# A change to a kernel

A Trainium2 kernel in raw Bass. Each change is traced through the code before it is run; then its result is given, and at the end why.

## The inputs

From the reference program:

~~~python
kernel_name = 'mk_decoder_preln_d1_seqx_r4_1f12a7'
~~~

The reference program's inputs, by name, type and shape:

~~~text
x: float32 [4, 1024, 256]
ctx_1024: float32 [4, 77, 256]
itok_BxS_1_4095: int32 [4, 1024]
L0_attn_in_proj_w: float32 [1024, 256]
L0_attn_conv_w: float32 [512, 1, 4]
L0_attn_x_proj_w: float32 [96, 512]
L0_attn_dt_proj_w: float32 [512, 64]
L0_attn_dt_proj_b: float32 [512]
L0_attn_A_log: float32 [512, 16]
L0_attn_D: float32 [512]
L0_attn_out_proj_w: float32 [256, 512]
L0_xattn_Wq: float32 [256, 256]
L0_xattn_bq: float32 [256]
L0_xattn_Wk: float32 [256, 256]
L0_xattn_bk: float32 [256]
L0_xattn_Wv: float32 [256, 256]
L0_xattn_bv: float32 [256]
L0_xattn_Wo: float32 [256, 256]
L0_xattn_bo: float32 [256]
L0_ffn_gate_w: float32 [8, 256]
L0_ffn_gate_up_w: float32 [8, 2048, 256]
L0_ffn_down_w: float32 [8, 256, 1024]
~~~

## The kernel

This version passes the check below. Parts that the changes do not touch are left out, as marked.

~~~python
import numpy as np
import concourse.bass as bass
from concourse import mybir
from collections import namedtuple
from contextlib import ExitStack
F32, BF16, I32, U32 = mybir.dt.float32, mybir.dt.bfloat16, mybir.dt.int32, mybir.dt.uint32
ACT = mybir.ActivationFunctionType
ALU = mybir.AluOpType
AXX = mybir.AxisListType.X
P = 128
BANK = 512
EPS = 1e-5
EXP_LIMIT = 30.0
EXP_LN = "natural_log_exp_and_others"
SILU = "silu_and_others"
PAIRS, SINGLES = 31, 9
STEPS = PAIRS + SINGLES
# ... lines 18 to 21 left out
NSLOTS = 8 * 4096 + 2 * P * 40
# ... lines 23 to 91 left out
Parts = namedtuple("Parts", "load_constants keep_chunks pool_program act_program dve_program pe_program first last")
def mamba_phase(nc, place, ident, x, in_w, conv_w, xproj_w, dtproj_w, dtproj_b, a_log, d_vec, out_w, ident_c, c_rows_dram, x1, attention):
    NB, T, DM = x.shape
    ED, KC = conv_w.shape
    N = a_log.shape[1]
    R = dtproj_w.shape[0]
    KD = DM // P
    KE = ED // P
    CT = BANK
    TI = CT // P
    HALVES = T // CT
    NCH = NB * HALVES
    STEPS = N * KE
    TOTAL = NCH * STEPS
    ONE_ROW, C0, B0 = R, R + 32, R + 32 + N
    A_RING, BXT, HC = 6, 3, 4
    AHEAD, LAG = 4, 5
    TAIL = KC - 1
    G = 4
    NG = N // G
    xv = x.rearrange("b (c i p) d -> (b c) p i d", p=P, i=TI)
    x1v = x1.rearrange("b (c i p) d -> (b c) p i d", p=P, i=TI)
    with ExitStack() as ctx:
        def sem(name):
            return ctx.enter_context(nc.semaphore(name))
        w_in = place("m_w_in", [P, KD, 2 * ED])
        w_x = place("m_w_x", [P, KE, P])
        w_dt = place("m_w_dt", [R + 1, ED])
        w_out = place("m_w_out", [P, KE, DM])
        wconv = place("m_wconv", [P, KE, KC])
        negA = place("m_negA", [P, KE, N])
        dvec = place("m_dvec", [P, KE])
        diag = place("m_diag", [P, KE, P])
        xd_bias = place("m_xd_bias", [P, 1])
        x_in = place("m_x_in", [P, TI, DM])
        x_res = place("m_x_res", [P, TI, DM])
        stats = place("m_stats", [P, TI, 6])
        mv = place("m_mv", [P, TI, 2])
        rstd = place("m_rstd", [P, TI])
        nmean = place("m_nmean", [P, TI])
        xnT = place("m_xnT", [P, KD, CT])
        xc = place("m_xc", [P, KE, CT])
        tail = place("m_tail", [P, KE, TAIL])
        tail_sum = place("m_tail_sum", [P, KE, TAIL])
        tail_tmp = place("m_tail_tmp", [P, KE, TAIL])
        xd_rows = place("m_xd_rows", [P, CT])
        bT = place("m_bT", [P, 2, TI, N])
        delta = [place(f"m_delta{n}", [P, KE, CT]) for n in range(2)]
        uT = [place(f"m_uT{n}", [P, TI, ED]) for n in range(2)]
        zT = [place(f"m_zT{n}", [P, TI, ED]) for n in range(2)]
        ygT = place("m_ygT", [P, KE, CT])
        u = place("m_u", [P, KE, CT])
        bxT = place("m_bxT", [P, BXT, TI, ED])
        a_ring = place("m_a_ring", [P, A_RING, CT])
        h_ring = place("m_h_ring", [P, 2, KE, CT])
        hc_ring = place("m_hc_ring", [P, HC, 2, CT])
        carry = place("m_carry", [P, N, KE])
        c_bc = place("m_c_bc", [P, N, CT])
        ps = ctx.enter_context(nc.psum_tensor("m_ps", [P, 8, BANK], F32))
        parts = attention(sem, ident, ps)
        Y, BX, J = 0, 4, 6
        x_loaded, w_in_loaded, consts = sem("m_x_loaded"), sem("m_w_in_loaded"), sem("m_consts")
        res_loaded, x1_stored = sem("m_res_loaded"), sem("m_x1_stored")
        blank, blanked, diag_ready = sem("m_blank"), sem("m_blanked"), sem("m_diag_ready")
        negA_ready = sem("m_negA_ready")
        ln_step, log_done, rstd_ready, xn_ready = sem("m_ln_step"), sem("m_log_done"), sem("m_rstd_ready"), sem("m_xn_ready")
        xt_done, in_done, z_done = sem("m_xt_done"), sem("m_in_done"), sem("m_z_done")
        yt_done, xp_done, bt_done = sem("m_yt_done"), sem("m_xp_done"), sem("m_bt_done")
        dt_done, ut_done, out_done = sem("m_dt_done"), sem("m_ut_done"), sem("m_out_done")
        emptied = [sem("m_emptied0"), sem("m_emptied1")]
        conv_step, tail_step, tail_added = sem("m_conv_step"), sem("m_tail_step"), sem("m_tail_added")
# ... lines 163 to 168 stand in the diff
        d_done, gated = sem("m_d_done"), sem("m_gated")
        N_CONST = 16 * 9
        LN = 2 * TI + 2
        bank_of = {"XT": (0, 1), "IN": (0, 1, 0, 1), "YT": (0, 0, 0, 0), "Z": (1, 0, 1, 0), "XP": (1,), "BT": (0,),
                   "DT": (1, 0, 1, 0), "UT": (1, 0, 1, 0), "OUT": (1, 0)}
        LN_AT = (51, 52, 53, 54)
        AGGR_AT = 60
        EPS_AT = 60
        RSTD_AT = 62
        APPLY_AT = 63
# ... lines 179 to 181 left out
        CONV_AT = (8, 9, 10, 11, 13, 14, 15, 16, 17, 18, 19, 20, 21, 23, 23, 24)
        D_AT = (7, 11, 15, 19)
        YT_AT = (21, 22, 23, 24)
        SILU_AT = 25
        Z_AT = (25, 26, 59, 61)
        XP_AT = 27
# ... lines 188 to 192 left out
        XT_OUT_AT = (2, 2)
# ... lines 194 to 199 left out
        BOUND_AT = (34, 35, 39, 40)
        DT_OUT_AT = (37, 38, 42, 43)
        EXP_AT = (35, 36, 40, 41)
        LN1_AT = (36, 37, 41, 42)
        fill_at = {"XT": XT_AT, "IN": IN_AT, "YT": YT_AT, "Z": Z_AT, "XP": (XP_AT,), "BT": (BT_AT,), "DT": DT_AT,
                   "UT": UT_AT, "OUT": OUT_AT}
# ... lines 206 to 227 stand in the diff
                attend(g)
        block = ctx.enter_context(nc.Block())
        @block.sync
        def _(sp):
            sp.dma_start(x_in[:], xv[0]).then_inc(x_loaded, 16)
            sp.dma_start(ident[:], ident_c).then_inc(w_in_loaded, 16)
            sp.dma_start(w_in[:], in_w.rearrange("(c p) e -> p c e", p=P)).then_inc(w_in_loaded, 16)
            xw = xproj_w.rearrange("(c p) f -> p c f", p=P)
            for dst, src in [(wconv[:], conv_w.rearrange("(c p) k -> p c k", p=P)),
                             (w_x[:, :, 0:R], xw[:, :, 0:R]),
                             (w_x[:, :, C0:C0 + N], xw[:, :, R + N:R + 2 * N]),
                             (w_x[:, :, B0:B0 + N], xw[:, :, R:R + N]),
                             (w_dt[0:R, :], dtproj_w), (w_dt[R:R + 1, :], dtproj_b),
                             (negA[:], a_log.rearrange("(c p) n -> p c n", p=P)), (dvec[:], d_vec),
                             (w_out[:], out_w.rearrange("(c p) d -> p c d", p=P))]:
                sp.dma_start(dst, src).then_inc(consts, 16)
            def c_rows(h):
                return c_rows_dram[(h + 1) // HALVES, :, ((h + 1) % HALVES) * CT:((h + 1) % HALVES + 1) * CT]
            def load_c(h, g):
                if h >= 0:
                    sp.wait_ge(hc_done, (STEPS * h + (g + 1) * G * KE) // 2)
                src = c_rows(h)[g * G:(g + 1) * G, :]
                sp.dma_start(c_bc[:, g * G:(g + 1) * G, :],
                             src.unsqueeze(0).to_broadcast([P, G, CT])).then_inc(cb_loaded[g], 16)
            for h in range(-1, NCH + 1):
                has_p, has_e = h + 1 < NCH, h - 1 >= 0
                if h + 2 < NCH:
                    sp.wait_ge(xt_done, KD * (h + 2))
                    sp.dma_start(x_in[:], xv[h + 2]).then_inc(x_loaded, 16)
                if h == NCH - 1:
                    sp.wait_ge(z_done, TI * NCH)
                    sp.wait_ge(ut_done, KE * NCH)
                    sp.wait_ge(dt_done, KE * NCH)
                    sp.wait_ge(a_ready, STEPS * (NCH - 1))
                    sp.wait_ge(bxT_ready, STEPS * (NCH - 1))
# ... lines 263 to 268 left out
                if has_p:
                    wait_emptied(sp, "XP", h + 1)
                    sp.dma_start(c_rows(h), xd_rows[C0:C0 + N, :]).then_inc(c_stored, 16)
                    sp.wait_ge(c_stored, 16 * (h + 2))
# ... lines 273 to 278 left out
                if has_p:
                    load_c(h, NG - 1)
            sp.wait_ge(x1_stored, 16 * NCH)
            parts.keep_chunks(sp)
        @block.gpsimd
        def _(pool):
            p = nc.gpsimd
            p.memset(w_x[:, :, R:C0], 0.0).then_inc(blank, 1)
            p.memset(xd_bias[:], 0.0).then_inc(blank, 1)
            pool.wait_ge(blank, 2)
            p.memset(xd_bias[ONE_ROW:ONE_ROW + 1, :], 1.0).then_inc(blanked, 1)
            pool.wait_ge(blanked, 1)
            def tail_sums(c):
                n = 5 * (c // HALVES)
                def w(k, width):
                    return wconv[:, :, k:k + 1].to_broadcast([P, KE, width])
                wait_emptied(pool, "IN", c - 1, KE - 1)
                wait_emptied(pool, "IN", c - 1, KE - 2)
                p.tensor_tensor(tail_sum[:], tail[:], w(0, TAIL), ALU.mult).then_inc(tail_step, 1)
                for k in range(1, TAIL):
                    some = TAIL - k
                    if k > 1:
                        pool.wait_ge(tail_step, n + 2 * k - 1)
                    p.tensor_tensor(tail_tmp[:, :, 0:some], tail[:, :, k:TAIL], w(k, some), ALU.mult).then_inc(tail_step, 1)
                    pool.wait_ge(tail_step, n + 2 * k)
                    p.tensor_tensor(tail_sum[:, :, 0:some], tail_sum[:, :, 0:some], tail_tmp[:, :, 0:some],
                                    ALU.add).then_inc(tail_step, 1)
            def pair(k):
                s = 2 * k
                c, n, e = s // STEPS, s % STEPS // KE, s % KE
                if e == 0 and n % G == 0:
                    pool.wait_ge(cb_loaded[n // G], 16 * (c + 1))
                pool.wait_ge(scan_done, s + 2)
                if c % HALVES == 0 and e + 2 == KE:
                    p.tensor_copy(carry[:, n, :], h_ring[:, n % 2, :, CT - 1]).then_inc(carried, 1)
                if k >= HC:
# ... lines 315 to 333 stand in the diff
                        pool.wait_ge(tail_step, 5 * (c // HALVES) + 5)
                        wait_emptied(pool, "IN", c, KE - 1)
                        wait_emptied(pool, "IN", c, KE - 2)
# ... lines 337 to 344 stand in the diff
        @block.scalar
        def _(act):
            a = nc.scalar
            def emptying(kind, c, i, done, count, out, **kw):
                act.wait_ge(done, count)
                empties(a.activation(out, kw.pop("src", bank(kind, c, i)), kw.pop("func", ACT.Copy), **kw), kind, c, i)
            def a_step(k):
                c, n, e = k // STEPS, k % STEPS // KE, k % KE
                if n == 0:
                    wait_emptied(act, "DT", c, e)
                if k >= A_RING:
                    act.wait_ge(scan_done, k - A_RING + 1)
                a.activation(a_ring[:, k % A_RING, :], delta[c % 2][:, e, :], ACT.Exp,
                             scale=negA[:, e, n:n + 1]).then_inc(a_ready, 1)
            def scale_u(k):
                c, n, i = k // STEPS, k % STEPS // KE, k % KE
                row = k // KE
                if n == 0 and i == 0:
                    wait_emptied(act, "UT", c, KE - 1)
                    wait_emptied(act, "UT", c, KE - 2)
                    wait_emptied(act, "BT", c)
                if i == 0 and row >= BXT:
                    act.wait_ge(bx_done, KE * (row - BXT) + KE)
                a.activation(bxT[:, row % BXT, i, :], uT[c % 2][:, i, :], ACT.Copy,
                             scale=bT[:, c % 2, i, n:n + 1]).then_inc(bxT_ready, 1)
            def softplus_exp(c, e):
                act.wait_ge(bounded, KE * c + e + 1)
                a.activation(delta[c % 2][:, e, :], delta[c % 2][:, e, :], ACT.Exp).then_inc(exp_done, 1)
# ... lines 373 to 436 stand in the diff
                        if s == LN1_AT[e]:
                            softplus_ln(c, e)
                    for e in range(KE):
# ... lines 440 to 447 stand in the diff
        def _(dve):
            v = nc.vector
            def scan(k):
                c, n, e = k // STEPS, k % STEPS // KE, k % KE
                row = k // KE
                dve.wait_ge(a_ready, k + 1)
                dve.wait_ge(bx_done, k + 1)
                if k >= 2 * KE:
                    dve.wait_ge(hc_done, (k - 2 * KE) // 2 + 1)
                    gone = row - 2
                    if e == 0 and gone // N % HALVES == 0:
                        dve.wait_ge(carried, gone // (N * HALVES) * N + gone % N + 1)
                initial = carry[:, n, e:e + 1] if c % HALVES else 0.0
                if c % HALVES and e == 0:
# ... lines 462 to 512 stand in the diff
                                conv(c, e, k)
                    for i in range(TI):
                        if s == Z_OUT_AT[i]:
                            dve.wait_ge(z_done, TI * c + i + 1)
                            if i == 0 and c >= 2:
                                dve.wait_ge(yt_done, KE * (c - 1))
# ... lines 519 to 533 stand in the diff
                            dve.wait_ge(out_done, 2 * (h - 1) + i + 1)
                            dve.wait_ge(res_loaded, 16 * h)
                            r = x_res[:, 2 * i:2 * i + 2, :]
                            empties(v.tensor_tensor(r, bank("OUT", h - 1, i).rearrange("p (i d) -> p i d", d=DM), r,
                                                    ALU.add), "OUT", h - 1, i)
            slots(slot, parts.dve_program(dve))
        @block.tensor
# ... lines 541 to 547 stand in the diff
                for i in range(TI):
                    last = t.transpose(out[:, i * P:(i + 1) * P], src(i), ident[:])
                last.then_inc(done, 1)
            def bx(k):
                row, e = k // KE, k % KE
                if e == 0:
# ... lines 554 to 556 left out
                turned(ps[:, BX + k % 2, :], lambda i: bxT[:, row % BXT, i, e * P:(e + 1) * P], bx_done)
            def y(k):
                c, n, e = k // STEPS, k % STEPS // KE, k % KE
                pe.wait_ge(hc_done, k // 2 + 1)
                for i in range(TI):
                    if n == 0 and e == 0 and c > 0:
                        pe.wait_ge(gated, TI * (c - 1) + i + 1)
                    last = t.matmul(ps[:, Y + i, e * P:(e + 1) * P], hc_ring[:, k // 2 % HC, e % 2, i * P:(i + 1) * P],
                                    ident[:], is_transpose=True, start=(n == 0 and e == 0), stop=(n == N - 1),
                                    skip_group_check=True)
                last.then_inc(y_done, 1)
            def d_term(c, e):
                if c == 0 and e == 0:
                    pe.wait_ge(diag_ready, KE)
                for i in range(TI):
# ... lines 572 to 579 stand in the diff
                    base = STEPS * h
                    if s < LAG:
                        if base + s - LAG >= 0:
                            y(base + s - LAG)
                    elif s in (7, 8):
                        y(base + 2 * s - 14)
                        y(base + 2 * s - 13)
                    elif s > 8:
                        y(base + s - LAG)
                if has_s:
                    for e in range(KE):
# ... lines 591 to 614 stand in the diff
                            if e == 0:
                                pe.wait_ge(gated, TI * h)
                            turned(begin("YT", h - 1, e), lambda j: zT[(h - 1) % 2][:, j, e * P:(e + 1) * P], yt_done)
                if has_p:
# ... lines 619 to 647 stand in the diff
                            if s == OUT_AT[i // 2] + 2 * (i % 2) + k // 2:
                                if i == 0 and k == 0:
                                    wait_emptied(pe, "YT", h - 1, KE - 1)
                                if i % 2 == 0 and k == 0:
                                    begin("OUT", h - 1, i // 2)
                                last = t.matmul(bank("OUT", h - 1, i // 2)[:, i % 2 * DM:(i % 2 + 1) * DM],
                                                ygT[:, k, i * P:(i + 1) * P], w_out[:, k, :], start=(k == 0),
                                                stop=(k == KE - 1))
                                if i % 2 == 1 and k == KE - 1:
                                    last.then_inc(out_done, 1)
            pe.wait_ge(w_in_loaded, 32)
            turn = parts.pe_program(pe)
            def attend(g):
                if g == ATTEND_AT[0, 6][0]:
                    pe.wait_ge(scan_done, TOTAL)
                if g == -1:
                    pe.wait_ge(gated, TI * NCH)
                if g == 0:
                    for n in range(2):
                        pe.wait_ge(emptied[n], fills[n])
                turn(g)
            slots(slot, attend)
def attention_parts(nc, place, weights, sem, ident, ps, experts, x1, ctx_t, pos, wq, wk, wv, wo, bq, bk, bv, bo, head_mask_c, v_mask_c,
                    inv_freq_c, gate_w, rank_c, route_c, rec_c, blank_c, steps_c, x2, xn2, spare, slots, tables):
    NBR, T, DM = x1.shape
    M = ctx_t.shape[1] // NBR
    NH, HD, E = 16, 16, gate_w.shape[1]
    HP = NH // 2
    KD = DM // P
    CH = BANK
    TI = CH // P
    NC = NBR * T // CH
    CB = T // CH
    HM = HP // 2 * M
# ... lines 682 to 684 left out
    REP = 3
# ... lines 686 to 695 left out
    TOTAL = HT * NC
    HALVES = 2 * NC
    FIRST = -2 * HT
# ... lines 699 to 703 left out
    X_RING = 5
# ... lines 705 to 718 left out
    xn, xnT = place("t_xn", [P, TI, DM]), place("t_xnT", [P, KD, CH])
# ... lines 720 to 727 left out
    lg, cand, where, both, upto = (place(f"t_{n}", [P, E, TI]) for n in ("lg", "cand", "where", "both", "upto"))
# ... lines 729 to 739 left out
    S_BANK, J_BANK, O_BANK, T_BANK = 0, 4, 5, 6
    angle_consts, k_consts, consts = sem("t_angle_consts"), sem("t_k_consts"), sem("t_consts")
# ... lines 742 to 744 left out
    x_loaded = sem("t_x_loaded")
    ln1, log1, rstd1_ready, xn_ready = sem("t_ln1"), sem("t_log1"), sem("t_rstd1_ready"), sem("t_xn_ready")
    ln2, log2, rstd2_ready, xn2_ready = sem("t_ln2"), sem("t_log2"), sem("t_rstd2_ready"), sem("t_xn2_ready")
    nmr2_ready = sem("t_nmr2_ready")
    xt_done, q_done, qt_done = sem("t_xt_done"), sem("t_q_done"), sem("t_qt_done")
    out_done, nt_done, lg_done = sem("t_out_done"), sem("t_nt_done"), sem("t_lg_done")
    emptied = sem("t_emptied")
# ... lines 752 to 758 left out
    blanked, zeroed, tabled = sem("t_blanked"), sem("t_zeroed"), sem("t_tabled")
    x2_stored, xn2_kept = sem("t_x2_stored"), sem("t_xn2_kept")
    V_FILLS = NBR * UNITS // 2
    N_ANGLE, N_K, N_CONST = 16 * 2, 16 * (3 + REP * KD), 16 * 12
    LN, ROPE = 2 * TI + 1, 6
# ... lines 764 to 769 left out
    nth = {job: n for n, job in enumerate(job for g in range(FIRST, TOTAL) for job in jobs(g))}
    C5, C6, C7 = NC - 3, NC - 2, NC - 1
    nth["RK", C5, 0] = len(nth)
    def wait_emptied(eng, kind, c, i=0):
        eng.wait_ge(emptied, nth[kind, c, i] + 1)
# ... lines 775 to 801 left out
    def late_bank(kind, c, i=0):
        return ps[:, (J_BANK, T_BANK + 1)[LATE[kind, c, i][0]], :]
    def wait_late(eng, kind, c, i=0):
        b, n = LATE[kind, c, i]
        eng.wait_ge(late[b], n + 1)
    def late_emptied(ins, kind, c, i=0):
        ins.then_inc(late[LATE[kind, c, i][0]], 1)
# ... lines 809 to 812 left out
    def load_x(sp, c):
        if c:
            sp.wait_ge(x_loaded, 16 * c)
        sp.dma_start(xa[c % X_RING][:], x1c[c]).then_inc(x_loaded, 16)
    def load_constants(sp):
        load_x(sp, 0)
        for loaded, pairs in (
# ... lines 820 to 832 left out
            for dst, src in pairs:
                sp.dma_start(dst, src).then_inc(loaded, 16)
# ... lines 835 to 895 left out
    def pool_program(pool):
# ... lines 897 to 905 left out
        def normalise(g):
            pool.wait_ge(recip_done, g + 1)
            tt(probs_of(g), probs_of(g), rtotal[:, g % 2, :].unsqueeze(2).to_broadcast([P, HP, M]),
               ALU.mult).then_inc(norm_done, 1)
        def half(t, n):
            return t[:].rearrange("p i (h d) -> p i h d", d=HD)[:, :, :, n * HD // 2:(n + 1) * HD // 2]
        def rope(c, k):
# ... lines 913 to 922 left out
            ins = (lambda: tt(rope_a[:], half(q_in, 0), table(cos_t), ALU.mult),
# ... lines 924 to 988 left out
    def act_program(act):
        a = nc.scalar
        def root(rstd, chain, log, c, ready):
            act.wait_ge(chain, LN * c + LN)
            a.activation(rstd[:], rstd[:], ACT.Ln).then_inc(log, 1)
            act.wait_ge(log, c + 1)
            a.activation(rstd[:], rstd[:], ACT.Exp, scale=-0.5).then_inc(ready, 1)
        def apply(c, out, nmr, rstd, nmr_ready, ready):
            act.wait_ge(nmr_ready, c + 1)
            for i in range(TI):
                a.activation(out[:, i, :], xa[c % X_RING][:, i, :], ACT.Identity, bias=nmr[:, i:i + 1],
                             scale=rstd[:, i:i + 1]).then_inc(ready, 1)
        def exps(g):
# ... lines 1002 to 1005 left out
            src, dst = scores_of(g), probs_of(g)
# ... lines 1007 to 1010 left out
        def turned(h, u):
            k, n = UNITS * h + u, ROWS[u]
            act.wait_ge(tr_done, k + 1)
            if k >= T_RING:
                act.wait_ge(pv_done, k - T_RING + 1)
            a.activation(pT[0:n, k % T_RING, :], ps[0:n, T_BANK + k % 2, :], ACT.Copy).then_inc(tr_evac, 1)
# ... lines 1017 to 1148 left out
        def measure(c, i, st, chain):
            v.bn_stats(st[:, i, :], xa[c % X_RING][:, i, :]).then_inc(chain, 1)
        def spread(c, st, mv, rstd, chain):
            for i in range(TI):
                dve.wait_ge(chain, LN * c + i + 1)
                v.bn_aggr(mv[:, i, :], st[:, i, :]).then_inc(chain, 1)
            dve.wait_ge(chain, LN * c + 2 * TI)
            v.tensor_scalar(rstd[:], mv[:, :, 1], EPS, None, ALU.add).then_inc(chain, 1)
# ... lines 1157 to 1178 left out
        done = [0]
# ... lines 1180 to 1449 left out
        def turned(src, done, bank=job_bank):
            for i in range(TI):
                last = t.transpose(bank[:, i * P:(i + 1) * P], src(i), ident[:])
            last.then_inc(done, 1)
        def projected(i, src, w, done, bank=job_bank):
# ... lines 1455 to 1530 left out
        def late_job(kind, c, i=0):
# ... lines 1532 to 1617 left out
def expert_weights(place, sem, tables, slots, gate_up_w, down_w):
    E, D, F2 = gate_up_w.shape
    KD, KF = D // P, F2 // 2 // P
# ... lines 1621 to 1642 left out
def experts_parts(nc, place, sem, ident, weights, xn2, tables, out, ps, gu_at, y_at, x_at, tabled, exp_done, o_evac, late_j,
# ... lines 1644 to 1646 left out
    _, E, KF, D = w2.shape
    F = KF * P
    KD = D // P
    X_RING = 4
# ... lines 1651 to 1662 left out
    x_loaded = [sem(f"e_x_loaded{i}") for i in range(X_RING)]
# ... lines 1664 to 1715 left out
        def turn_x(s):
            n = len(tiles_of(s)) * P
            act.wait_ge(x_turned, s + 1)
            nc.scalar.activation(xT[:, s % 2, :, 0:n], x_bank(s)[:, 0:KD * n].rearrange("p (c t) -> p c t", c=KD),
                                 ACT.Copy).then_inc(xT_ready, 1)
# ... lines 1721 to 1762 left out
        def turn_x(s):
            n = len(tiles_of(s))
            pe.wait_ge(x_loaded[s % X_RING], 16 * loads_of[s])
            if s == 0:
                pe.wait_ge(emptied, jobs_done)
            if s == 1:
                pe.wait_ge(tr_evac, units * halves)
            if s:
                pe.wait_ge(xT_ready, s)
            for c in range(KD):
                for i in range(n):
                    last = t.transpose(x_bank(s)[:, (c * n + i) * P:(c * n + i + 1) * P],
                                       xg[:, s % X_RING, i, c * P:(c + 1) * P], ident[:])
            last.then_inc(x_turned, 1)
# ... lines 1777 to 1823 left out
def decoder_layer(nc, a, out):
    NB, T, DM = a["x"].shape
    N = a["a_log"].shape[1]
    NTOK = NB * T
    E, F2 = a["gate_up_w"].shape[0], a["gate_up_w"].shape[2]
    NT = NTOK // P
    c_rows = nc.dram_tensor("c_rows", (NB, N, T), F32).ap()
# ... lines 1831 to 1834 left out
    with ExitStack() as ctx:
        tables = ctx.enter_context(nc.sbuf_tensor("tables", [1, 3, STEPS], I32))
        start = -(-nc.sbuf_base // 32) * 32
        ctx.enter_context(nc.sbuf_tensor("arena", [P, ARENA], F32))
        def place(name, shape, dt=F32):
            return nc.alloc_sbuf_tensor_at(name, shape, dt, offset=start + 4 * MAP[name])
        def sem(name):
            return ctx.enter_context(nc.semaphore(name))
        ident = place("m_ident", [P, P])
# ... lines 1844 to 1853 left out
def kernel(**inputs):
# ... lines 1855 to 1857 left out
    B, T, D = i["x"].shape
    ED, _, KC = i["L0_attn_conv_w"].shape
    N = i["L0_attn_A_log"].shape[1]
    E = i["L0_ffn_gate_w"].shape[0]
    HD = 16
    NTOK = B * T
# ... lines 1864 to 1867 left out
    M = i["ctx_1024"].shape[1]
    G = -(-(P // HD) * M // P)
# ... lines 1870 to 1874 left out
        ident=np.eye(P, dtype=f32),
# ... lines 1876 to 1884 left out
        blank=np.stack([NTOK + np.arange(NSLOTS) % P, np.zeros(NSLOTS)], 1).astype(f32).reshape(P, -1),
# ... lines 1886 to 1898 left out
~~~

## The check

Each version is built for the chip and then run in the instruction-level simulator with its race detector on. The run must end, and the outputs must be finite and agree with the reference within bounds. A version can fail by a data race, a semaphore race, a deadlock, NaN or inf, wrong values, a read of memory that it has not written, or a refusal by the build. The simulator fills memory that was never written with NaN and refuses most reads of bytes that still belong to an earlier tile. The race detector takes semaphore waits and drains, with what follows from them, as order. Queue order serves between TensorE's matmuls and transposes, except in the row-tile case below; on another engine it does not order a compute instruction's write after an earlier compute instruction's read, whatever the distance. It also counts as data races, when nothing orders them, two engines on one PSUM bank and 32-partition quadrant, reads included; two matmuls from different row tiles of one tiling mode into one bank and quadrant; and two Pool instructions in which different Q7 cores both read or both write the same 16 partitions, the cores being counted from each operand's start partition. A wait on an engine's compute instruction covers its earlier compute instructions. Most reads of SBUF or PSUM bytes last written under another tensor's name are refused, padding included.

## Change 1, to the kernel above

~~~diff
--- before.py
+++ after.py
@@ -163,6 +163,7 @@
         silu_done, z_silu = sem("m_silu_done"), sem("m_z_silu")
         c_stored = sem("m_c_stored")
         cb_loaded = [sem(f"m_cb_loaded{g}") for g in range(NG)]
+        tapped = sem("m_tapped")
         bounded, exp_done, ln_done, u_done = sem("m_bounded"), sem("m_exp_done"), sem("m_ln_done"), sem("m_u_done")
         a_ready, bxT_ready, bx_done = sem("m_a_ready"), sem("m_bxT_ready"), sem("m_bx_done")
         scan_done, hc_done, y_done, carried = sem("m_scan_done"), sem("m_hc_done"), sem("m_y_done"), sem("m_carried")
@@ -206,22 +207,28 @@
         order = sorted(((kind, i) for kind, at in fill_at.items() for i in range(len(at))),
                        key=lambda f: fill_at[f[0]][f[1]])
         nth, fills = {}, [0, 0]
-        for h in range(-1, NCH + 1):
+        for h in range(0, NCH + 1):
             for kind, i in order:
                 c = h - 1 if kind in ("YT", "OUT") else h + 1
                 if 0 <= c < NCH:
                     nth[kind, c, i] = fills[bank_of[kind][i]]
                     fills[bank_of[kind][i]] += 1
+        first_bank = {"XT": (J, J + 1), "IN": (Y, Y + 1, Y + 2, Y + 3), "Z": (J, J + 1, BX, BX + 1), "XP": (Y,),
+                      "BT": (Y + 1,), "DT": (J, J + 1, BX, BX + 1), "UT": (Y + 2, Y + 3, Y, Y + 1)}
+        first_emptied = {kind: sem(f"m_first_{kind.lower()}") for kind in first_bank}
         def bank(kind, c, i=0):
-            return ps[:, J + bank_of[kind][i], :]
+            return ps[:, J + bank_of[kind][i] if c or kind not in first_bank else first_bank[kind][i], :]
         def wait_emptied(eng, kind, c, i=0):
-            eng.wait_ge(emptied[bank_of[kind][i]], nth[kind, c, i] + 1)
+            if c == 0 and kind in first_bank:
+                eng.wait_ge(first_emptied[kind], i + 1)
+            else:
+                eng.wait_ge(emptied[bank_of[kind][i]], nth[kind, c, i] + 1)
         def empties(ins, kind, c, i=0):
-            ins.then_inc(emptied[bank_of[kind][i]], 1)
+            ins.then_inc(first_emptied[kind] if c == 0 and kind in first_bank else emptied[bank_of[kind][i]], 1)
         def slots(body, attend):
             for h in range(-2, NCH + 1):
                 for s in range(STEPS):
-                    body(h, s, STEPS * h + s, 0 <= h + 1 < NCH, 0 <= h < NCH, h - 1 >= 0)
+                    body(h, s, STEPS * h + s, 0 < h + 1 < NCH, 0 <= h < NCH, h - 1 >= 0)
                     for g in ATTEND_AT.get((h - NCH, s), ()):
                         attend(g)
             for g in range(0, parts.last):
@@ -315,19 +322,29 @@
                     pool.wait_ge(y_done, 2 * (k - HC) + 2)
                 p.tensor_tensor(hc_ring[:, k % HC, :, :], h_ring[:, n % 2, e:e + 2, :],
                                 c_bc[:, n, :].unsqueeze(1).to_broadcast([P, 2, CT]), ALU.mult).then_inc(hc_done, 1)
+            def normalise(c):
+                pool.wait_ge(rstd_ready, c + 1)
+                for i in range(TI):
+                    p.tensor_scalar(x_in[:, i, :], x_in[:, i, :], nmean[:, i:i + 1], rstd[:, i:i + 1],
+                                    ALU.add, ALU.mult).then_inc(xn_ready, 1)
+            def delta_x(c, e):
+                wait_emptied(pool, "DT", c, e)
+                p.tensor_tensor(u[:, e, :], delta[c % 2][:, e, :], xc[:, e, :], ALU.mult).then_inc(u_done, 1)
+            def opening():
+                pool.wait_ge(consts, N_CONST)
+                for e in range(KE):
+                    p.tensor_tensor(diag[:, e, :], ident[:], dvec[:, e:e + 1].to_broadcast([P, P]),
+                                    ALU.mult).then_inc(diag_ready, 1)
+                normalise(1)
+                for e in range(KE):
+                    delta_x(0, e)
             def slot(h, s, at, has_p, has_s, has_e):
                 c = h + 1
-                if s == APPLY_AT and h + 2 < NCH:
-                    pool.wait_ge(rstd_ready, h + 3)
-                    for i in range(TI):
-                        p.tensor_scalar(x_in[:, i, :], x_in[:, i, :], nmean[:, i:i + 1], rstd[:, i:i + 1],
-                                        ALU.add, ALU.mult).then_inc(xn_ready, 1)
+                if h == -1 and s == 0:
+                    opening()
+                if s == APPLY_AT and h != -1 and h + 2 < NCH:
+                    normalise(h + 2)
                 if has_p:
-                    if c == 0 and s == 0:
-                        pool.wait_ge(consts, N_CONST)
-                        for e in range(KE):
-                            p.tensor_tensor(diag[:, e, :], ident[:], dvec[:, e:e + 1].to_broadcast([P, P]),
-                                            ALU.mult).then_inc(diag_ready, 1)
                     if s == 0 and c % HALVES:
                         tail_sums(c)
                     if s == SILU_AT and c % HALVES:
@@ -337,8 +354,7 @@
                         p.tensor_tensor(xc[:, :, 0:TAIL], xc[:, :, 0:TAIL], tail_sum[:], ALU.add).then_inc(tail_added, 1)
                     for e in range(KE):
                         if s == U_AT[e]:
-                            wait_emptied(pool, "DT", c, e)
-                            p.tensor_tensor(u[:, e, :], delta[c % 2][:, e, :], xc[:, e, :], ALU.mult).then_inc(u_done, 1)
+                            delta_x(c, e)
                 if has_s and s % 2 == 1:
                     pair(at // 2)
             slots(slot, parts.pool_program(pool))
@@ -373,64 +389,98 @@
             def softplus_ln(c, e):
                 act.wait_ge(exp_done, KE * c + e + 1)
                 a.activation(delta[c % 2][:, e, :], delta[c % 2][:, e, :], ACT.Ln, bias=1.0).then_inc(ln_done, 1)
+            def root(c):
+                act.wait_ge(ln_step, LN * c + LN)
+                a.activation(rstd[:], rstd[:], ACT.Ln).then_inc(log_done, 1)
+                act.wait_ge(log_done, c + 1)
+                a.activation(rstd[:], rstd[:], ACT.Exp, scale=-0.5).then_inc(rstd_ready, 1)
+            def x_proj_out(c):
+                emptying("XP", c, 0, xp_done, c + 1, xd_rows[:], func=ACT.Identity, bias=xd_bias[:])
+            def b_out(c):
+                emptying("BT", c, 0, bt_done, c + 1, bT[:, c % 2, :, :],
+                         src=bank("BT", c).rearrange("p (i f) -> p i f", f=P)[:, :, B0:B0 + N])
+            def u_out(c, e):
+                emptying("UT", c, e, ut_done, KE * c + e + 1, uT[c % 2][:, :, e * P:(e + 1) * P],
+                         src=bank("UT", c, e).rearrange("p (i f) -> p i f", f=P))
+            def opening():
+                def silu(e):
+                    wait_emptied(act, "IN", 0, e)
+                    a.activation(xc[:, e, :], xc[:, e, :], ACT.Silu).then_inc(silu_done, 1)
+                def tap(e):
+                    act.wait_ge(in_done, e + 1)
+                    a.activation(xc[:, e, :], bank("IN", 0, e), ACT.Copy,
+                                 scale=wconv[:, e, TAIL:TAIL + 1]).then_inc(tapped, 1)
+                def gate(i):
+                    emptying("Z", 0, i, z_done, i + 1, zT[0][:, i, :], func=ACT.Silu)
+                for i in range(KD):
+                    emptying("XT", 0, i, xt_done, i + 1, xnT[:, i, :])
+                act.wait_ge(consts, N_CONST)
+                a.activation(negA[:], negA[:], ACT.Exp).then_inc(negA_ready, 1)
+                act.wait_ge(negA_ready, 1)
+                a.activation(negA[:], negA[:], ACT.Copy, scale=-1.0).then_inc(negA_ready, 1)
+                act.wait_ge(negA_ready, 2)
+                a.preload_act_table_set(SILU)
+                for e in range(KE):
+                    tap(e)
+                silu(0)
+                gate(0)
+                silu(1)
+                gate(1)
+                silu(2)
+                gate(2)
+                silu(3)
+                act.wait_ge(blanked, 1)
+                x_proj_out(0)
+                gate(3)
+                a.preload_act_table_set(EXP_LN)
+                b_out(0)
+                root(1)
+                for e in range(KE):
+                    softplus_exp(0, e)
+                    softplus_ln(0, e)
+                for e in range(KE):
+                    u_out(0, e)
             def slot(h, s, at, has_p, has_s, has_e):
+                if h == -1 and s == 0:
+                    opening()
                 if 0 <= at + AHEAD < TOTAL:
                     a_step(at + AHEAD)
                 if 0 <= at + AHEAD + KE < TOTAL:
                     scale_u(at + AHEAD + KE)
                 c = h + 1
-                if s == RSTD_AT and h + 2 < NCH:
-                    act.wait_ge(ln_step, LN * (h + 2) + LN)
-                    a.activation(rstd[:], rstd[:], ACT.Ln).then_inc(log_done, 1)
-                    act.wait_ge(log_done, h + 3)
-                    a.activation(rstd[:], rstd[:], ACT.Exp, scale=-0.5).then_inc(rstd_ready, 1)
+                if s == RSTD_AT and h != -1 and h + 2 < NCH:
+                    root(h + 2)
                 if has_p:
                     for i in range(KD):
                         if s == XT_OUT_AT[i]:
                             act.wait_ge(z_done, TI * c)
                             emptying("XT", c, i, xt_done, KD * c + i + 1, xnT[:, i, :])
-                    if c == 0 and s == XT_OUT_AT[1]:
-                        act.wait_ge(consts, N_CONST)
-                        a.activation(negA[:], negA[:], ACT.Exp).then_inc(negA_ready, 1)
-                        act.wait_ge(negA_ready, 1)
-                        a.activation(negA[:], negA[:], ACT.Copy, scale=-1.0).then_inc(negA_ready, 1)
-                        act.wait_ge(negA_ready, 2)
-                        a.preload_act_table_set(SILU)
-                    if c == 0:
-                        for e in range(KE):
-                            if s == CONV_AT[KC * e + KC - 1] + 1:
-                                wait_emptied(act, "IN", c, e)
-                                a.activation(xc[:, e, :], xc[:, e, :], ACT.Silu).then_inc(silu_done, 1)
                 if has_e:
                     for i in range(KE):
                         if s == YT_OUT_AT[i]:
                             if i == 0 and h >= 2:
                                 act.wait_ge(out_done, 2 * (h - 1))
                             emptying("YT", h - 1, i, yt_done, KE * (h - 1) + i + 1, ygT[:, i, :])
-                if s == SILU_AT and (has_p or has_s):
-                    if c and has_p:
+                if s == SILU_AT and h >= 0 and (has_p or has_s):
+                    if has_p:
                         if c % HALVES:
                             act.wait_ge(tail_added, c // HALVES + 1)
                         else:
                             wait_emptied(act, "IN", c, KE - 1)
                             wait_emptied(act, "IN", c, KE - 2)
                         a.activation(xc[:], xc[:], ACT.Silu).then_inc(silu_done, 1)
-                    if has_s:
+                    if has_s and h:
                         for i in (TI - 2, TI - 1):
                             wait_emptied(act, "Z", h, i)
                         a.activation(zT[h % 2][:, :, :], zT[h % 2][:, :, :], ACT.Silu).then_inc(z_silu, 1)
                     a.preload_act_table_set(EXP_LN)
                 if has_p:
                     if s == XP_OUT_AT:
-                        if c == 0:
-                            act.wait_ge(blanked, 1)
-                        else:
-                            act.wait_ge(c_stored, 16 * c)
-                            act.wait_ge(dt_done, KE * c)
-                        emptying("XP", c, 0, xp_done, c + 1, xd_rows[:], func=ACT.Identity, bias=xd_bias[:])
+                        act.wait_ge(c_stored, 16 * c)
+                        act.wait_ge(dt_done, KE * c)
+                        x_proj_out(c)
                     if s == BT_OUT_AT:
-                        emptying("BT", c, 0, bt_done, c + 1, bT[:, c % 2, :, :],
-                                 src=bank("BT", c).rearrange("p (i f) -> p i f", f=P)[:, :, B0:B0 + N])
+                        b_out(c)
                     for e in range(KE):
                         if s == EXP_AT[e]:
                             softplus_exp(c, e)
@@ -440,8 +490,7 @@
                         if s == UT_OUT_AT[e]:
                             if e == 0 and c >= 2:
                                 act.wait_ge(bxT_ready, STEPS * (c - 1))
-                            emptying("UT", c, e, ut_done, KE * c + e + 1, uT[c % 2][:, :, e * P:(e + 1) * P],
-                                     src=bank("UT", c, e).rearrange("p (i f) -> p i f", f=P))
+                            u_out(c, e)
             a.preload_act_table_set(EXP_LN)
             slots(slot, parts.act_program(act))
         @block.vector
@@ -462,51 +511,89 @@
                     dve.wait_ge(carried, c // HALVES * N + n + 1)
                 v.tensor_tensor_scan(h_ring[:, n % 2, e, :], a_ring[:, k % A_RING, :], ps[:, BX + k % 2, :], initial,
                                      ALU.mult, ALU.add).then_inc(scan_done, 1)
+            def keep_tail(c, e):
+                v.tensor_copy(tail[:, e, :], bank("IN", c, e)[:, CT - TAIL:CT])
             def conv(c, e, k):
-                done = TAIL * (KE * c + e)
+                done = TAIL * (KE * c + e) - KE if c else (TAIL - 1) * e - 1
                 src, tap = bank("IN", c, e), TAIL - k
                 if k == 0:
                     dve.wait_ge(in_done, KE * c + e + 1)
-                    if c:
-                        dve.wait_ge(d_done, KE * (c - 1) + e + 1)
+                    dve.wait_ge(d_done, KE * (c - 1) + e + 1)
                     v.tensor_scalar(xc[:, e, :], src, wconv[:, e, tap:tap + 1], None, ALU.mult).then_inc(conv_step, 1)
                     if c % HALVES == 0:
-                        v.tensor_copy(tail[:, e, :], src[:, CT - TAIL:CT])
+                        keep_tail(c, e)
                     return
-                dve.wait_ge(conv_step, done + k)
+                if c == 0 and k == 1:
+                    dve.wait_ge(tapped, e + 1)
+                else:
+                    dve.wait_ge(conv_step, done + k)
                 ins = v.scalar_tensor_tensor(out=xc[:, e, k:CT], in0=src[:, 0:CT - k], scalar=wconv[:, e, tap:tap + 1],
                                              in1=xc[:, e, k:CT], op0=ALU.mult, op1=ALU.add)
                 if k < TAIL:
                     ins.then_inc(conv_step, 1)
                 else:
                     empties(ins, "IN", c, e)
+            def measure(c, i):
+                dve.wait_ge(x_loaded, 16 * (c + 1))
+                v.bn_stats(stats[:, i, :], x_in[:, i, :]).then_inc(ln_step, 1)
+            def aggregate(c):
+                for i in range(TI):
+                    dve.wait_ge(ln_step, LN * c + i + 1)
+                    v.bn_aggr(mv[:, i, :], stats[:, i, :]).then_inc(ln_step, 1)
+            def spread(c):
+                dve.wait_ge(ln_step, LN * c + 2 * TI)
+                if c:
+                    dve.wait_ge(xn_ready, TI * c)
+                v.tensor_scalar(rstd[:], mv[:, :, 1], EPS, None, ALU.add).then_inc(ln_step, 1)
+                v.tensor_scalar(nmean[:], mv[:, :, 0], -1.0, None, ALU.mult).then_inc(ln_step, 1)
+            def bound(c, e):
+                dve.wait_ge(dt_done, KE * c + e + 1)
+                if c >= 2:
+                    dve.wait_ge(a_ready, STEPS * (c - 1))
+                v.tensor_scalar(delta[c % 2][:, e, :], bank("DT", c, e), EXP_LIMIT, None, ALU.min).then_inc(bounded, 1)
+            def delta_out(c, e):
+                dve.wait_ge(ln_done, KE * c + e + 1)
+                empties(v.tensor_tensor(delta[c % 2][:, e, :], bank("DT", c, e), delta[c % 2][:, e, :], ALU.max),
+                        "DT", c, e)
+            def opening():
+                dve.wait_ge(consts, N_CONST)
+                for e in range(KE):
+                    conv(0, e, 1)
+                    keep_tail(0, e)
+                    for k in range(2, KC):
+                        conv(0, e, k)
+                for i in range(TI):
+                    measure(1, i)
+                aggregate(1)
+                spread(1)
+                for e in range(KE):
+                    bound(0, e)
+                for e in range(KE):
+                    delta_out(0, e)
             def slot(h, s, at, has_p, has_s, has_e):
                 if has_s:
                     scan(at)
+                if h == -1 and s == 0:
+                    opening()
                 c = h + 1
-                if h + 2 < NCH:
-                    n = LN * (h + 2)
+                if h != -1 and h + 2 < NCH:
                     for i in range(TI):
                         if s == LN_AT[i]:
-                            dve.wait_ge(x_loaded, 16 * (h + 3))
-                            v.bn_stats(stats[:, i, :], x_in[:, i, :]).then_inc(ln_step, 1)
+                            measure(h + 2, i)
                     if s == AGGR_AT:
-                        for i in range(TI):
-                            dve.wait_ge(ln_step, n + i + 1)
-                            v.bn_aggr(mv[:, i, :], stats[:, i, :]).then_inc(ln_step, 1)
+                        aggregate(h + 2)
                     if s == EPS_AT:
-                        dve.wait_ge(ln_step, n + 2 * TI)
-                        v.tensor_scalar(rstd[:], mv[:, :, 1], EPS, None, ALU.add).then_inc(ln_step, 1)
-                        v.tensor_scalar(nmean[:], mv[:, :, 0], -1.0, None, ALU.mult).then_inc(ln_step, 1)
+                        spread(h + 2)
                 if has_e and s in GATE_AT:
                     dve.wait_ge(y_done, STEPS * h)
-                    dve.wait_ge(z_silu, h)
+                    if h == 1:
+                        wait_emptied(dve, "Z", 0, TI - 1)
+                    else:
+                        dve.wait_ge(z_silu, h - 1)
                     for i in (0, 1) if s == GATE_AT[0] else (2, 3):
                         z = zT[(h - 1) % 2][:, i, :]
                         v.tensor_tensor(z, ps[:, Y + i, :], z, ALU.mult).then_inc(gated, 1)
                 if has_p:
-                    if c == 0 and s == 0:
-                        dve.wait_ge(consts, N_CONST)
                     for e in range(KE):
                         for k in range(KC):
                             if s == CONV_AT[KC * e + k]:
@@ -519,15 +606,9 @@
                             empties(v.tensor_copy(zT[c % 2][:, i, :], bank("Z", c, i)), "Z", c, i)
                     for e in range(KE):
                         if s == BOUND_AT[e]:
-                            dve.wait_ge(dt_done, KE * c + e + 1)
-                            if c >= 2:
-                                dve.wait_ge(a_ready, STEPS * (c - 1))
-                            v.tensor_scalar(delta[c % 2][:, e, :], bank("DT", c, e), EXP_LIMIT, None,
-                                            ALU.min).then_inc(bounded, 1)
+                            bound(c, e)
                         if s == DT_OUT_AT[e]:
-                            dve.wait_ge(ln_done, KE * c + e + 1)
-                            empties(v.tensor_tensor(delta[c % 2][:, e, :], bank("DT", c, e), delta[c % 2][:, e, :],
-                                                    ALU.max), "DT", c, e)
+                            delta_out(c, e)
                 if has_e:
                     for i in range(2):
                         if s == OUT_OUT_AT[i]:
@@ -541,7 +622,7 @@
         def _(pe):
             t = nc.tensor
             def begin(kind, c, i=0):
-                if nth[kind, c, i]:
+                if (kind, c, i) in nth and nth[kind, c, i]:
                     pe.wait_ge(emptied[bank_of[kind][i]], nth[kind, c, i])
                 return bank(kind, c, i)
             def turned(out, src, done):
@@ -572,8 +653,72 @@
                     last = t.matmul(ps[:, Y + i, e * P:(e + 1) * P], xc[:, e, i * P:(i + 1) * P], diag[:, e, :],
                                     start=False, stop=False, skip_group_check=True)
                 last.then_inc(d_done, 1)
+            def turn_x(c, i):
+                pe.wait_ge(xn_ready, TI * c + TI)
+                turned(begin("XT", c, i), lambda j: x_in[:, j, i * P:(i + 1) * P], xt_done)
+            def project_x(c, e, k):
+                if e == 0 and k == 0:
+                    wait_emptied(pe, "XT", c, 0)
+                    wait_emptied(pe, "XT", c, 1)
+                out = begin("IN", c, e) if k == 0 else bank("IN", c, e)
+                last = t.matmul(out, w_in[:, k, e * P:(e + 1) * P], xnT[:, k, :], start=(k == 0), stop=(k == KD - 1))
+                if k == KD - 1:
+                    last.then_inc(in_done, 1)
+            def project_z(c, i, k):
+                out = begin("Z", c, i) if k == 0 else bank("Z", c, i)
+                last = t.matmul(out, xnT[:, k, i * P:(i + 1) * P], w_in[:, k, ED:2 * ED], start=(k == 0),
+                                stop=(k == KD - 1))
+                if k == KD - 1:
+                    last.then_inc(z_done, 1)
+            def project_xc(c, k):
+                if c == 0 and k == 0:
+                    pe.wait_ge(consts, N_CONST)
+                    pe.wait_ge(blank, 1)
+                pe.wait_ge(silu_done, k + 1 if c == 0 else KE + c)
+                if k == 0:
+                    begin("XP", c)
+                last = t.matmul(bank("XP", c), w_x[:, k, :], xc[:, k, :], start=(k == 0), stop=(k == KE - 1))
+                if k == KE - 1:
+                    last.then_inc(xp_done, 1)
+            def turn_b(c):
+                wait_emptied(pe, "XP", c)
+                turned(begin("BT", c), lambda j: xd_rows[:, j * P:(j + 1) * P], bt_done)
+            def project_dt(c, e):
+                t.matmul(begin("DT", c, e), w_dt[:, e * P:(e + 1) * P], xd_rows[0:R + 1, :], start=True,
+                         stop=True).then_inc(dt_done, 1)
+            def turn_u(c, e):
+                pe.wait_ge(u_done, KE * c + e + 1)
+                turned(begin("UT", c, e), lambda j: u[:, e, j * P:(j + 1) * P], ut_done)
+            def opening():
+                def gate(i):
+                    for k in range(KD):
+                        project_z(0, i, k)
+                for i in range(KD):
+                    turn_x(0, i)
+                for e in range(KE):
+                    for k in range(KD):
+                        project_x(0, e, k)
+                gate(0)
+                gate(1)
+                project_xc(0, 0)
+                project_xc(0, 1)
+                gate(2)
+                project_xc(0, 2)
+                gate(3)
+                project_xc(0, 3)
+                wait_emptied(pe, "XP", 0)
+                for e in range(KE):
+                    if e == KE - 1:
+                        wait_emptied(pe, "Z", 0, e)
+                    project_dt(0, e)
+                turn_b(0)
+                wait_emptied(pe, "BT", 0)
+                for e in range(KE):
+                    turn_u(0, e)
             def slot(h, s, at, has_p, has_s, has_e):
                 c = h + 1
+                if h == -1 and s == 0:
+                    opening()
                 if 0 <= at + 1 < TOTAL:
                     bx(at + 1)
                 if has_s or (h == NCH and s < LAG):
@@ -591,24 +736,13 @@
                         if s == D_AT[e]:
                             d_term(h, e)
                 if has_p:
-                    if c == 0 and s == XP_AT:
-                        pe.wait_ge(consts, N_CONST)
-                        pe.wait_ge(blank, 1)
                     for i in range(KD):
                         if s == XT_AT[i]:
-                            pe.wait_ge(xn_ready, TI * c + TI)
-                            turned(begin("XT", c, i), lambda j: x_in[:, j, i * P:(i + 1) * P], xt_done)
+                            turn_x(c, i)
                     for e in range(KE):
                         for k in range(KD):
                             if s == IN_AT[e] + k:
-                                if e == 0 and k == 0:
-                                    wait_emptied(pe, "XT", c, 0)
-                                    wait_emptied(pe, "XT", c, 1)
-                                out = begin("IN", c, e) if k == 0 else bank("IN", c, e)
-                                last = t.matmul(out, w_in[:, k, e * P:(e + 1) * P], xnT[:, k, :], start=(k == 0),
-                                                stop=(k == KD - 1))
-                                if k == KD - 1:
-                                    last.then_inc(in_done, 1)
+                                project_x(c, e, k)
                 if has_e:
                     for e in range(KE):
                         if s == YT_AT[e]:
@@ -619,29 +753,17 @@
                     for i in range(TI):
                         for k in range(KD):
                             if s == Z_AT[i] + k:
-                                out = begin("Z", c, i) if k == 0 else bank("Z", c, i)
-                                last = t.matmul(out, xnT[:, k, i * P:(i + 1) * P], w_in[:, k, ED:2 * ED], start=(k == 0),
-                                                stop=(k == KD - 1))
-                                if k == KD - 1:
-                                    last.then_inc(z_done, 1)
+                                project_z(c, i, k)
                     for k in range(KE):
                         if s == XP_AT + k:
-                            pe.wait_ge(silu_done, k + 1 if c == 0 else KE + c)
-                            if k == 0:
-                                begin("XP", c)
-                            last = t.matmul(bank("XP", c), w_x[:, k, :], xc[:, k, :], start=(k == 0), stop=(k == KE - 1))
-                            if k == KE - 1:
-                                last.then_inc(xp_done, 1)
+                            project_xc(c, k)
                     if s == BT_AT:
-                        wait_emptied(pe, "XP", c)
-                        turned(begin("BT", c), lambda j: xd_rows[:, j * P:(j + 1) * P], bt_done)
+                        turn_b(c)
                     for e in range(KE):
                         if s == DT_AT[e]:
-                            t.matmul(begin("DT", c, e), w_dt[:, e * P:(e + 1) * P], xd_rows[0:R + 1, :], start=True,
-                                     stop=True).then_inc(dt_done, 1)
+                            project_dt(c, e)
                         if s == UT_AT[e]:
-                            pe.wait_ge(u_done, KE * c + e + 1)
-                            turned(begin("UT", c, e), lambda j: u[:, e, j * P:(j + 1) * P], ut_done)
+                            turn_u(c, e)
                 if has_e:
                     for i in range(TI):
                         for k in range(KE):
~~~

### Trace

1. Hunks in diff order. (a) New semaphore `tapped`. (b) `nth`/`fills` start at h=0; `first_bank` and seven `first_emptied` semaphores for chunk 0; `bank`, `wait_emptied`, `empties` branch on c==0; `has_p` becomes `0 < h + 1 < NCH`. (c) Pool: `normalise`, `delta_x`, `opening` (diag, x_in, u). (d) ACT: `root`, `x_proj_out`, `b_out`, `u_out`, `opening` (xnT, negA, xc, zT[0], xd_rows, bT, rstd, delta, uT); the `z_silu` count changes. (e) DVE: `keep_tail`, `conv` counts, `measure`/`aggregate`/`spread`/`bound`/`delta_out`, `opening`, gate wait. (f) PE: `begin`, helpers, `opening`.

2. Sizes. `CONV_AT` has 16 entries and `BOUND_AT` 4, so KE=4, KC=4, TAIL=3, TI=4. `XT` has two banks, so KD=2. Banks: Y=0..3, BX=4,5, J=6,7. LN=10. The `Z_AT`/`RSTD_AT` values with `bx(at + 1)` fit STEPS=64.

3. Does chunk 0 still get its layer norm? At h=-2 the tests `h != -1 and h + 2 < NCH` hold, so `measure(0)`, `aggregate(0)`, `spread(0)`, `root(0)` and `normalise(0)` run there. At h=-1 they are excluded and `opening` handles chunk 1; at h=0 chunk 2. No chunk is skipped or repeated. With `has_p` false at h=-1, chunk 0's other jobs under the slots' `has_p` on Pool, ACT, DVE and PE appear only in the openings.

4. PE opening, first fills. `turn_x(0, i)` waits `xn_ready` 4 and fills banks 6, 7. ACT empties them into xnT. `project_x(0,0,0)` waits first XT 1 and 2, then IN fills banks 0..3. `gate(0)`, `gate(1)` fill 6, 7, already emptied; `gate(2)`, `gate(3)` fill 4, 5, unused before.

5. XP in bank 0 while IN 0 is being read? `project_xc(0, 0)` waits `silu_done` 1; `silu(0)` waits first IN 1, which comes from conv k=3, after `keep_tail(0,0)` and the k=1,2 reads; the ACT tap preceded on that side. Bank 0 is free. The gates between XP's four matmuls go to banks 4 and 5, so no start flag clears XP's bits.

6. DT in 6,7,4,5: PE waits XP emptied. `x_proj_out(0)` follows gates 0,1,2 on ACT, so one wait covers banks 6, 7, 4. For e=3, bank 5, `wait_emptied(pe, "Z", 0, e)` asks first Z 4, which is `gate(3)`. BT in bank 1: IN 1 ended before `silu(1)`. UT in 2,3,0,1: IN 2 and 3 ended, XP was emptied, and `wait_emptied(pe, "BT", 0)` stands before `turn_u`. Each reuse has its wait.

7. Suspicion: the first fill of banks 6 and 7 at h=0 has nth 0, so `begin` waits for nothing; are DVE's DT reads ordered before it? `turn_u(0, e)` waits `u_done` up to 4; `delta_x(0, e)` waits first DT e+1. PE has therefore passed all four `delta_out`. This also serves BX banks 4 and 5 before `bx(0)` at h=-1, s=63.

8. Banks 0..3 pass from UT (read by ACT) to `y(0)`. `y(0)` waits `hc_done` 1, from `pair(0)` after `scan_done` 2, whose scans wait `a_ready`; `a_step(0)` runs at at=-4, after `opening` on ACT, so its completion covers the four `u_out`. Bits are cleared by y's start at n=0, e=0.

9. Does the interleave deadlock? PE: z0, z1, xc0 (silu 1), xc1 (silu 2), z2, xc2 (silu 3), z3, xc3 (silu 4). ACT: silu0, gate0 (z_done 1), silu1, gate1, silu2, gate2 (z_done 3), silu3, `x_proj_out`, gate3 (z_done 4). gate2 needs z2, which needs only silu 2, already issued; silu3 follows, then xc3, then `xp_done`. It moves through.

10. Second half: PE DT0..2, wait Z 4, DT3, `turn_b`; ACT `b_out`, then `root(1)` waits `ln_step` 20. DVE after its convs waits `x_loaded` 32; SP loads xv[1] at h=-1 after `xt_done` 2. DVE `spread(1)` gives 20 and does not depend on ACT past `tapped`. Then bound, softplus, `delta_out`; Pool `normalise(1)` waits `rstd_ready` 2 and then `delta_x`; PE `turn_u`; ACT `u_out`. No cycle.

11. `conv_step` by hand. Chunk 0: done=2e-1, k=1 and k=2 increment. e=0: k=2 waits 1, k=3 waits 2; e=3: waits 7 and 8. Total 8. Chunk 1: done=12+3e-4=8+3e; e=0: k=0 makes 9, k=1 waits 9, k=3 waits 11. The last, e=3: k=3 waits 20, after increments 18, 19, 20. Counts agree for later chunks, 12 each.

12. Tap values: ACT writes `xc[:, e, :]` as bank times `wconv[..., TAIL:TAIL + 1]`, the same as k=0 of `conv`. DVE k=1 waits `tapped` e+1, so ACT and DVE never share bank e at once. wconv is covered by the `consts` waits on both. ACT Copy with a pointer scale and a PSUM source is an allowed affine form; the Trainium skill's ScalarE page gives scale as a per-partition pointer operand.

13. Tail: `keep_tail(0, e)` has no increment. Pool's `tail_sums(1)` waits first IN 4 and 3, from conv k=3, later on DVE, so the copy is covered.

14. LN overwrites. `spread(1)` writes rstd and nmean after `xn_ready` 4, past Pool's readers. `measure(1, i)` overwrites stats that `bn_aggr` of chunk 0 read; DVE has passed `tapped`, which chains through `in_done`, `xn_ready`, `rstd_ready` to `ln_step` 10. mv is covered likewise. `spread(2)` waits 8, met by Pool's opening. `normalise(1)` overwrites x_in after `ln_step` 20.

15. z counts: `z_silu` now increments from h=1. Gating chunk 0 at h=1 waits first Z 4, gate(3), the last of four Silu writes. At h=2 it waits 1, the increment made at h=1. Chunk 0 is not given Silu twice, since `has_s and h` excludes h=0.

16. xc and u reuse by chunk 1: `conv(1, e, 0)` waits `d_done` e+1; PE reached d_term after `u_done` 4, so Pool's reads are behind it. `delta_x(1, e)` writes u after DT of chunk 1, behind PE's `turn_u(0)`. xnT for chunk 1 waits `z_done` 4. xd_rows for chunk 1 waits `c_stored` 16 and `dt_done` 4, and `xp_done` 2 lies after `turn_b(0)` on PE.

17. Semaphore races: each `first_emptied` has one incrementing engine (DVE for IN, DT; ACT otherwise), in index order. `emptied` keeps only chunks from 1, and `fills` matches that in the final attend wait. Eight semaphores are added; the printed mamba names come to about fifty, but those of other parts are partly left out.

18. Table sets: Ln/Exp run under `EXP_LN`, Silu after `preload_act_table_set(SILU)`, back before `root(1)`. The diag build in Pool's opening keeps its single `consts` wait and its place at h=-1, s=0 after `normalise(0)`; its accesses did not change. Lines 554-556 and 263-268 are left out; the change does not touch them.

19. Weighing: no fault was found. The riskiest new access is the wait-free first main-phase fill of banks 6 and 7, closed by `pe.wait_ge(u_done, KE * c + e + 1)` together with `wait_emptied(pool, "DT", c, e)`. Remaining risk lies in unseen lines and the semaphore total. The forecast is that the version should pass.

Verdict before the run: it passes the check (chance of passing: 90 in 100).

### Result

The version passed the check.

## Why change 1 passed

A near version failed with a data race:

~~~text
PsumBankConflict: PSUM bank conflict (core 0): Activation READ(m_ps) and the earlier DVE READ(m_ps) both use PSUM bank 0, partitions 0-31, and nothing orders them: the earlier instruction is DVE instruction #11 and engine Activation is only synchronized with DVE instructions through #10.
Prior Instruction I-7897 : DVE TensorCopy wait:S[m_in_done]>=1 out=[dt.float32@m_tail_73_set:[[12, 128], [1, 3]]] in=[dt.float32@m_ps_set+509:[[4096, 128], [1, 3]]] 
[cut]
~~~

From that version to this one:

~~~diff
--- before.py
+++ after.py
@@ -559,7 +559,7 @@
                 dve.wait_ge(consts, N_CONST)
                 for e in range(KE):
-                    dve.wait_ge(in_done, e + 1)
+                    conv(0, e, 1)
                     keep_tail(0, e)
-                    for k in range(1, KC):
+                    for k in range(2, KC):
                         conv(0, e, k)
                 for i in range(TI):
~~~

The easiest place to break is the first chunk's convolution, where two engines now read one fresh PSUM bank. ACT's `tap(e)` reads `bank("IN", 0, e)` after `act.wait_ge(in_done, e + 1)`. DVE's `keep_tail(0, e)` reads the last 3 columns of the same bank and has no wait of its own.

In the near version DVE's loop ran `dve.wait_ge(in_done, e + 1)` and then `keep_tail(0, e)`. Both engines were then released by the same matmul, and nothing ordered one read against the other. The message shows it: a DVE TensorCopy waiting `S[m_in_done]>=1`, reading `m_ps_set+509` into `m_tail`, against an Activation READ of bank 0. That read is likely `tap(0)`; its instruction is not printed.

Here `conv(0, e, 1)` comes first, and with c == 0 and k == 1 it runs `dve.wait_ge(tapped, e + 1)`. The tap increments `tapped`, so its read is over before the k=1 instruction, and `keep_tail` follows that wait on DVE's queue. The wait stood in the near version only if `conv` was the same there; no other line differs in the diff shown, so it came after the copy.

The rule is in the check and the message: two engines on one PSUM bank and quadrant conflict, reads included. The Trainium skill's PSUM page says the same of ScalarE and VectorE reads.

On a chip. No chip run of this version is shown, and a pass in the simulator leaves that open.

The trace in hindsight. The forecast was right. Step 12 decided it: "DVE k=1 waits `tapped` e+1, so ACT and DVE never share bank e at once." That holds, but the step does not say that `keep_tail(0, e)` must come after that wait. Step 13 checks the copy only against Pool's `tail_sums(1)`, and step 19 names banks 6 and 7 as the riskiest place, so the place where the near version failed is closed without being singled out.

One detail of step 17 is false: `emptied` does not keep only chunks from 1, since YT and OUT are not in `first_bank` and their chunk 0 fills still count there. Its conclusion holds, because the `nth` loop counts those fills at h=1, so `fills` still matches. The counts in steps 11, 14 and 15 recount correctly. Step 2 infers KD and STEPS from lists; the message's 12-element `m_tail` row agrees with KE=4 and TAIL=3. Steps 17 and 18 rested partly on left-out lines; the pass settles their doubts about the build and the semaphore total.

To carry over: when a PSUM read is moved to a second engine, check every remaining read of that bank, small copies included, for an order against the new reader, such as a wait by either engine that covers the other's read; a shared wait on the producer orders neither read against the other.
